# A change to a kernel

A Trainium2 kernel in Tile for eight cores. Each change is traced through the code before it is run; then its result is given, and at the end why.

## The inputs

From the reference program:

~~~python
kernel_name = 'mk_perceiver_d1_seqx_r2_d00bf1'
~~~

The reference program's inputs, by name, type and shape, before any split over the cores:

~~~text
x: bfloat16 [1, 512, 512]
ctx_1024: bfloat16 [1, 8192, 512]
L0_xattn_Wq: bfloat16 [512, 512]
L0_xattn_bq: bfloat16 [512]
L0_xattn_Wk: bfloat16 [512, 512]
L0_xattn_bk: bfloat16 [512]
L0_xattn_Wv: bfloat16 [512, 512]
L0_xattn_bv: bfloat16 [512]
L0_xattn_Wo: bfloat16 [512, 512]
L0_xattn_bo: bfloat16 [512]
L0_attn_W_Q: bfloat16 [512, 512]
L0_attn_W_K: bfloat16 [512, 512]
L0_attn_W_V: bfloat16 [512, 512]
L0_attn_W_O: bfloat16 [512, 512]
L0_attn_q_ln_w: bfloat16 [32]
L0_attn_q_ln_b: bfloat16 [32]
L0_attn_k_ln_w: bfloat16 [32]
L0_attn_k_ln_b: bfloat16 [32]
L0_attn_sparse_W_V: bfloat16 [16, 32, 128]
L0_attn_sparse_W_O: bfloat16 [16, 128, 32]
L0_ffn_Wg: bfloat16 [512, 8]
L0_ffn_W1: bfloat16 [8, 512, 1024]
L0_ffn_b1: bfloat16 [8, 1024]
L0_ffn_W2: bfloat16 [8, 1024, 512]
L0_ffn_b2: bfloat16 [8, 512]
~~~

## The kernel

This version passes the check below. Parts that the changes do not touch are left out, as marked.

~~~python
import concourse.bass as bass
import concourse.tile as tile
from concourse import mybir
from concourse.masks import make_identity
# ... lines 5 to 10 stand in the diff
PSUM = bass.MemoryType.PSUM
GROUPS = [list(range(8))]
ALL = ("core_a", "core_b", "hbm")
def input_shard_spec():
    return {
        "L0_ffn_W1": (ALL, None, None),
# ... lines 17 to 19 left out
def kernel(tc, ins, outs):
# ... lines 21 to 23 left out
    ctx = ins["ctx_1024"]
    pid = nc.sync.partition_id()
    V, S, T, G, SY = nc.vector, nc.scalar, nc.tensor, nc.gpsimd, nc.sync
    from contextlib import ExitStack
    with ExitStack() as st:
        cst = st.enter_context(tc.tile_pool(name="cst", bufs=1))
        wk = st.enter_context(tc.tile_pool(name="wk", bufs=2))
        w1p = st.enter_context(tc.tile_pool(name="w1p", bufs=1))
        pp = st.enter_context(tc.tile_pool(name="pp", bufs=4))
        ps_s = st.enter_context(tc.tile_pool(name="ps_s", bufs=3, space=PSUM))
        ps_o = st.enter_context(tc.tile_pool(name="ps_o", bufs=1, space=PSUM))
        ps_m = st.enter_context(tc.tile_pool(name="ps_m", bufs=1, space=PSUM))
        S.preload_act_table_set("natural_log_exp_and_others")
        def mm(o, l, r, start=True, stop=True, tp=None):
            T.matmul(o, lhsT=l, rhs=r, start=start, stop=stop, tile_position=tp)
        xs = cst.tile([128, 4, 512], BF, name="xs", tag="E")
        WkT = cst.tile([128, 4, 512], BF, name="WkT")
        WqT = cst.tile([128, 4, 512], BF, name="WqT")
# ... lines 42 to 48 stand in the diff
            SY.dma_start_transpose(out=ctxT[:, :, k * 256:(k + 1) * 256],
                                   in_=ctx[0, bass.ds(pid * 1024 + k * 256, 256), :])
        for i in range(4):
            SY.dma_start(out=xs[:, i, :], in_=x[0, i * 128:(i + 1) * 128, :])
        wload(WqT, "L0_xattn_Wq", 0, 1)
        wload(WkT, "L0_xattn_Wk", 0, 1)
        cload(0)
        wload(WvT, "L0_xattn_Wv", 0, 1)
        for k in range(1, 4):
            cload(k)
        for t, n in ((WqT, "q"), (WkT, "k"), (WvT, "v")):
# ... lines 60 to 65 stand in the diff
        make_identity(nc, idb[:])
        eps = cst.tile([128, 1], F32, name="eps")
        G.memset(eps[:], 1e-5)
        tiny = cst.tile([64, 1], F32, name="tiny")
        G.memset(tiny[:], 1e-18)
        rowok = cst.tile([64, 1], BF, name="rowok")
        G.memset(rowok[:], 0.0)
        for b in range(2):
            G.memset(rowok[32 * b:32 * b + 16, :], 1.0)
        def col4(name, dram, eng):
# ... lines 76 to 78 left out
            G.tensor_copy(f[:], t[:])
            return f
        bq = col4("bq", ins["L0_xattn_bq"], S)
        ones = cst.tile([128, 128], BF, name="ones")
        G.memset(ones[:], 1.0)
        bvf = col4("bv", ins["L0_xattn_bv"], G)
        blk = cst.tile([128, 128], BF, name="blk")
# ... lines 86 to 93 stand in the diff
            st6 = wk.tile([n, 6], F32, name=name + "6")
            V.bn_stats(st6[:], xin)
            mv = wk.tile([n, 2], F32, name=name + "mv")
            V.bn_aggr(mv[:], st6[:])
            rs = wk.tile([n, 1], F32, name=name + "rs")
            S.activation(rs[:], mv[:, 1:2], ACT.Ln, bias=eps[:n])
            S.activation(rs[:], rs[:], ACT.Exp, scale=-0.5)
            return mv, rs
        xnT = cst.tile([128, 4, 512], BF, name="xnT", tag="F")
# ... lines 103 to 110 stand in the diff
            p = ps_m.tile([128, 512], F32, name="pm")
# ... lines 112 to 132 stand in the diff
            for c in range(4):
                mm(p[:], WkT[:, c, g * 128:(g + 1) * 128], ctxT[:, c, ks], c == 0, c == 3)
            if eng == "S":
                S.copy(kT[:, g, ks], p[:])
            else:
                V.tensor_copy(kT[:, g, ks], p[:])
        def v_unit(g, lo, hi):
            p = ps_m.tile([128, hi - lo, 128], F32, name="pm")
            for kt in range(lo, hi):
                for c in range(4):
                    mm(p[:, kt - lo, :], ctxT[:, c, kt * 128:(kt + 1) * 128], WvT[:, c, g * 128:(g + 1) * 128], c == 0, c == 3)
            V.tensor_copy(vN[:, g, lo:hi, :], p[:])
        def combine(g):
# ... lines 146 to 161 stand in the diff
                SY.dma_start(out=aff[32 * j:32 * j + 32, i:i + 1], in_=ins[f"L0_attn_{n}"][:].rearrange("(p o) -> p o", o=1))
        afff = cst.tile([128, 4], F32, name="afff")
        G.tensor_scalar(afff[:, 0:2], aff[:, 0:2], SC, 0.0, OP.mult, OP.bypass)
        G.tensor_copy(afff[:, 2:4], aff[:, 2:4])
        swv = cst.tile([128, 16, 128], BF, name="swv")
        for h in range(4):
            SY.dma_start(out=swv[32 * h:32 * h + 32], in_=ins["L0_attn_sparse_W_V"].rearrange("h j k -> j h k"))
        swo = cst.tile([128, 16, 32], BF, name="swo")
        SY.dma_start(out=swo[:], in_=ins["L0_attn_sparse_W_O"].rearrange("h k d -> k h d"))
        wg = cst.tile([128, 4, 8], BF, name="wg")
        SY.dma_start(out=wg[:], in_=ins["L0_ffn_Wg"].rearrange("(c p) e -> p c e", p=128))
        w1 = cst.tile([128, 4, 1024], BF, name="w1")
        SY.dma_start(out=w1[:], in_=ins["L0_ffn_W1"][0].rearrange("(c p) h -> p c h", p=128))
        w2 = cst.tile([128, 8, 512], BF, name="w2")
        SY.dma_start(out=w2[:], in_=ins["L0_ffn_W2"][0].rearrange("(c p) h -> p c h", p=128))
        b1 = cst.tile([128, 8], BF, name="b1")
        SY.dma_start(out=b1[:], in_=ins["L0_ffn_b1"][0].rearrange("(c p) -> p c", p=128))
        b1f = cst.tile([128, 8], F32, name="b1f")
        G.tensor_copy(b1f[:], b1[:])
        b2 = cst.tile([8, 512], BF, name="b2")
        SY.dma_start(out=b2[:], in_=ins["L0_ffn_b2"][:, :])
# ... lines 183 to 214 stand in the diff
            V.tensor_scalar(owT[:, 0:16], p[:], 1.0 / 128, 0.0, OP.mult, OP.bypass)
        def m_unit(r0):
            p = ps_s.tile([64, 2, 512], F32, name="sp")
            for r in (r0, r0 + 1):
                for b in range(2):
                    c, j = divmod(2 * r + b, 4)
# ... lines 221 to 242 stand in the diff
            sps[t] = [ps_s.tile([128, 2, 512], F32, name="sp") for _ in range(2)]
            for j in range(4):
                r0 = 32 * j
                mm(sps[t][j // 2][:, j % 2, :], kT[r0:r0 + 32, g, kt * 128:(kt + 1) * 128], qT[r0:r0 + 32, g, :], tp=(r0, 0))
# ... lines 247 to 253 stand in the diff
                mm(st8["pd"][r0:r0 + 32, :], ones[:, 0:32], src[:, j, :], first, last, tp=(0, r0))
        def values(t):
            g, kt = divmod(t, 8)
            if kt == 0:
                st8["po"] = ps_o.tile([128, 512], F32, name="po")
# ... lines 259 to 273 stand in the diff
                    S.copy(snd[:, g, :, 64:128], sv)
                else:
# ... lines 276 to 284 stand in the diff
        for t in range(32):
# ... lines 286 to 297 stand in the diff
        mm(xb[:], ones[0:1, 0:64], bor[0:1, :], False, False)
        for c in range(4):
# ... lines 300 to 335 stand in the diff
            p2 = ps_s.tile([128, 2, 512], F32, name="sp")
            pq = p2[:, 0, 0:256]
            for g in range(4):
                for c in range(4):
                    mm(pq[:, g * 64:(g + 1) * 64], wT[:, i, c, g * 128:(g + 1) * 128], x1T[:, c, :], c == 0, c == 3)
            sq = wk.tile([128, 256], BF, name="sq")
            S.activation(sq[:], pq, ACT.Square)
            return pq, p2[:, 1, 0:256], sq
        def head_norm2(i, pq, pv, sq):
            mm(pv, blk[:], sq[:])
            S.activation(rstd[:, i], pv, ACT.Ln, bias=eps[:])
            S.activation(rstd[:, i], rstd[:, i], ACT.Exp, scale=-0.5)
            o = qk[:, i].rearrange("p g t -> p (g t)")
# ... lines 349 to 376 stand in the diff
                    for g in range(4):
                        for j2 in range(2):
                            j = 2 * hp + j2
                            js = slice(32 * j, 32 * j + 32)
                            o = t2 * 256 + g * 64
                            mm(sp[:, j2, o:o + 64], kE[js, g].rearrange("p r t -> p (r t)")[:, 2 * tp + t2::4], qk[js, 0, g, :], tp=(32 * j, 0))
                Pv = P2[tp][:].rearrange("p t (g j) q -> p j (t g) q", j=4)[:, 2 * hp:2 * hp + 2]
                S.activation(Pv, sp[:].rearrange("p j (x q) -> p j x q", q=64), ACT.Exp)
        def ztile(t):
            P = P2[t // 2][:, t % 2]
            for h in range(16):
# ... lines 388 to 409 stand in the diff
        V.bn_stats(st6[:], z[:])
# ... lines 411 to 417 stand in the diff
            S.activation(junk2[:], z[:], ACT.Sign, bias=nB[:, i:i + 1], accum_out=sB[:, i:i + 1])
            V.tensor_scalar(junk[:], z[:], tA[:, i:i + 1], 0.0, OP.is_ge, OP.add, accum_out=cA[:, i:i + 1])
            V.tensor_scalar(D[:, i:i + 1], sd[:], width, 0.0, OP.mult, OP.bypass)
            V.scalar_tensor_tensor(u[:], sB[:, i:i + 1], -0.5, cA[:, i:i + 1], OP.mult, OP.add)
            V.tensor_scalar(u[:], u[:], 256.0, floor, OP.subtract, OP.max)
            V.reciprocal(r[:], u[:])
# ... lines 424 to 482 stand in the diff
        m8 = wk.tile([64, 8], F32, name="m8")
        V.max(m8[:], lg[:])
        nm1 = wk.tile([64, 1], F32, name="nm1")
        V.tensor_scalar(nm1[:], m8[:, 0:1], -1.0, 0.0, OP.mult, OP.bypass)
        gt = wk.tile([64, 8], F32, name="gt")
        S.activation(gt[:], lg[:], ACT.Exp, bias=nm1[:])
        mk = wk.tile([64, 8], F32, name="mk")
        V.tensor_scalar(mk[:], lg[:], m8[:, 1:2], 0.0, OP.is_ge, OP.bypass)
# ... lines 491 to 502 left out
        def gate_T():
            pt = ps_m.tile([128, 5, 64], BF, name="pm")
            for i in range(4):
                T.transpose(pt[:, i, :], gsel[:, i].rearrange("t e a -> t (e a)"), idb[:64, :64])
            T.transpose(pt[0:8, 4, :], gw[:], idb[:64, :64])
            V.tensor_copy(gS[:], pt[:, 0:4, :])
# ... lines 509 to 517 stand in the diff
            p = p.rearrange("p (r i a) -> p r i a", r=8, i=4)
            if m % 2:
                V.tensor_scalar(ho, p, b1f[:, m:m + 1], 0.0, OP.add, OP.max)
            else:
                S.activation(ho, p, ACT.Relu, bias=b1f[:, m:m + 1])
            if m == 3:
                gate_T()
            if m == 6:
                xb = resume(*x2c)
                mm(xb[:], gT[:], b2[:], False, False)
# ... lines 528 to 536 stand in the diff
                S.copy(ys[:, i, 0:256], p[:, 0:256])
                V.tensor_copy(ys[:, i, 256:512], p[:, 256:512])
            elif i % 2:
                V.tensor_copy(ys[:, i, :], p)
            else:
                S.copy(ys[:, i, :], p)
            if i >= 2:
                lo = 0 if i == 2 else 3
                tile_mesh_alltoall_device(tc, yr[:, lo:i + 1].rearrange("p i d -> p (i d)"), ys[:, lo:i + 1].rearrange("p i d -> p (i d)"),
                                          "R (S a) f -> S (R a) f", replica_groups=GROUPS)
# ... lines 547 to 559 stand in the diff
~~~

## The check

Each version is built for the chip and then run in the instruction-level simulator with its race detector on. The run must end, and the outputs must be finite and agree with the reference within bounds. A version can fail by a data race, a semaphore race, a deadlock, NaN or inf, wrong values, a read of memory that it has not written, or a refusal by the build. The simulator fills memory that was never written with NaN and refuses most reads of bytes that still belong to an earlier tile. Tile gives a tile its slot at its first write; tiles of one tag take their slots in the order in which the code first writes them, while other ready work may be reordered; a deadlock over slots is found when the kernel is built.

## Change 1, to the kernel above

~~~diff
--- before.py
+++ after.py
@@ -5,6 +5,7 @@
 from concourse.kernels.custom_comms.mesh import tile_mesh_allgather_device, tile_mesh_alltoall_device
 BF = mybir.dt.bfloat16
 F32 = mybir.dt.float32
+I32 = mybir.dt.int32
 ACT = mybir.ActivationFunctionType
 OP = mybir.AluOpType
 AX = mybir.AxisListType
@@ -42,7 +43,7 @@
         WvT = cst.tile([128, 4, 512], BF, name="WvT")
         WoT = cst.tile([128, 4, 512], BF, name="WoT")
         WOT = cst.tile([128, 4, 512], BF, name="WOT")
-        ctxT = cst.tile([128, 4, 1024], BF, name="ctxT")
+        ctxT = cst.tile([128, 4, 1024], BF, name="ctxT", tag="A")
         def wload(t, n, lo, hi):
             SY.dma_start_transpose(out=t[:, :, lo * 128:hi * 128], in_=ins[n][lo * 128:hi * 128, :])
         def cload(k):
@@ -60,6 +61,9 @@
             wload(t, "L0_xattn_W" + n, 1, 4)
         wload(WoT, "L0_xattn_Wo", 0, 4)
         wload(WOT, "L0_attn_W_O", 0, 4)
+        wT = cst.tile([128, 2, 4, 512], BF, name="wT")
+        for i, n in enumerate(("L0_attn_W_Q", "L0_attn_W_K")):
+            SY.dma_start_transpose(out=wT[:, i], in_=ins[n][:, :])
         idw = cst.tile([128, 512], BF, name="idw")
         V.memset(idw[:], 0.0)
         idb = cst.tile([128, 128], BF, name="idb")
@@ -86,8 +90,6 @@
         G.memset(blk[:], 0.0)
         for b in range(4):
             G.memset(blk[32 * b:32 * b + 32, 32 * b:32 * b + 32], 1.0 / 32)
-        cen = cst.tile([128, 128], BF, name="cen")
-        G.tensor_sub(cen[:], idb[:], blk[:])
         zero = cst.tile([128, 32], BF, name="zero")
         G.memset(zero[:], 0.0)
         def ln_stats(xin, n, name):
@@ -103,8 +105,9 @@
         qT = cst.tile([128, 4, 512], BF, name="qT", tag="C")
         kT = cst.tile([128, 4, 1024], BF, name="kT", tag="D")
         vN = cst.tile([128, 4, 8, 128], BF, name="vN", tag="B")
-        snd = cst.tile([128, 4, 8, 128], BF, name="snd", tag="G")
+        snd = cst.tile([128, 4, 8, 128], BF, name="snd")
         rcv = cst.tile([128, 4, 8, 128], BF, name="rcv")
+        rdall = cst.tile([128, 4, 64], F32, name="rdall")
         aT = cst.tile([128, 4, 64], BF, name="aT")
         SC = 32 ** -0.5
         def warm(n, rhs=None):
@@ -112,21 +115,40 @@
             for _ in range(n):
                 mm(p[:], idw[:, 0:128], idw[:] if rhs is None else rhs)
         def x_tiles():
+            xn = [wk.tile([128, 512], BF, name=f"xn{i % 2}") for i in range(4)]
             warm(7)
-            for i in range(4):
-                mv, rs = ln_stats(xs[:, i, :], 128, "lx")
-                xn = wk.tile([128, 512], BF, name="xn")
-                V.tensor_scalar(xn[:], xs[:, i, :], mv[:, 0:1], rs[:], OP.subtract, OP.mult)
+            sts = {}
+            def apply(i):
+                mv, rs = sts[i]
+                V.tensor_scalar(xn[i][:], xs[:, i, :], mv[:, 0:1], rs[:], OP.subtract, OP.mult)
                 pt = ps_s.tile([128, 4, 128], BF, name="sp")
                 for c in range(4):
-                    T.transpose(pt[:, c, :], xn[:, c * 128:(c + 1) * 128], idb[:])
-                S.copy(xnT[:, :, i * 128:(i + 1) * 128], pt[:])
-                warm(1)
+                    T.transpose(pt[:, c, :], xn[i][:, c * 128:(c + 1) * 128], idb[:])
+                if i < 2:
+                    warm(1)
+                return pt
+            pts = {}
+            sts[0] = ln_stats(xs[:, 0, :], 128, "lx0")
+            sts[1] = ln_stats(xs[:, 1, :], 128, "lx1")
+            pts[0] = apply(0)
+            sts[2] = ln_stats(xs[:, 2, :], 128, "lx2")
+            pts[1] = apply(1)
+            S.copy(xnT[:, :, 0:128], pts[0][:])
+            sts[3] = ln_stats(xs[:, 3, :], 128, "lx3")
+            pts[2] = apply(2)
+            S.copy(xnT[:, :, 128:256], pts[1][:])
+            pts[3] = apply(3)
+            V.tensor_copy(xnT[:, :, 256:384], pts[2][:])
+            S.copy(xnT[:, :, 384:512], pts[3][:])
         def q_unit(g, pool=ps_m, nm="pm"):
             p = pool.tile([128, 512], F32, name=nm)
             for c in range(4):
                 mm(p[:], WqT[:, c, g * 128:(g + 1) * 128], xnT[:, c, :], c == 0, c == 3)
-            V.tensor_scalar(qT[:, g, :], p[:], bq[:, g:g + 1], SC, OP.add, OP.mult)
+            if g == 0:
+                S.activation(qT[:, g, 0:256], p[:, 0:256], ACT.Identity, bias=bq[:, g:g + 1])
+                V.tensor_scalar(qT[:, g, 256:512], p[:, 256:512], bq[:, g:g + 1], 0.0, OP.add, OP.bypass)
+            else:
+                V.tensor_scalar(qT[:, g, :], p[:], bq[:, g:g + 1], 0.0, OP.add, OP.bypass)
         def k_unit(g, hf, lo=0, hi=512, eng="V"):
             ks = slice(hf * 512 + lo, hf * 512 + hi)
             p = ps_m.tile([128, hi - lo], F32, name="pm")
@@ -146,16 +168,14 @@
             p = ps_m.tile([128, 128], F32, name="pm")
             for r in range(8):
                 mm(p[:], idb[:], rcv[:, g, r, :], r == 0, r == 7)
-            rd = wk.tile([128, 64], F32, name="rd")
-            V.reciprocal(rd[:], p[:, 64:128])
-            V.tensor_tensor(aT[:, g, :], p[:, 0:64], rd[:], OP.mult)
+            V.reciprocal(rdall[:, g, :], p[:, 64:128])
+            V.tensor_tensor(aT[:, g, :], p[:, 0:64], rdall[:, g, :], OP.mult)
         xo = cst.tile([64, 512], BF, name="xo")
         SY.dma_start(out=xo[:], in_=x[0, bass.ds(pid * 64, 64), :])
         bor = cst.tile([1, 512], BF, name="bor")
         SY.dma_start(out=bor[0:1, :], in_=ins["L0_xattn_bo"][:].rearrange("(o d) -> o d", o=1))
-        wqk = cst.tile([128, 3, 4, 512], BF, name="wqk")
-        for i, n in enumerate(("L0_attn_W_Q", "L0_attn_W_K", "L0_attn_W_V")):
-            SY.dma_start(out=wqk[:, i], in_=ins[n].rearrange("(g p) d -> p g d", p=128))
+        wv = cst.tile([128, 4, 512], BF, name="wv")
+        SY.dma_start(out=wv[:], in_=ins["L0_attn_W_V"].rearrange("(g p) d -> p g d", p=128))
         aff = cst.tile([128, 4], BF, name="aff")
         for j in range(4):
             for i, n in enumerate(("q_ln_w", "q_ln_b", "k_ln_w", "k_ln_b")):
@@ -183,32 +203,42 @@
         bvr = cst.tile([128, 4, 64], BF, name="bvr")
         for c in range(4):
             G.tensor_scalar(bvr[:, c, :], ones[:, 0:64], bvf[:, c:c + 1], 0.0, OP.mult, OP.bypass)
-        wT = cst.tile([128, 2, 4, 512], BF, name="wT")
         U = cst.tile([128, 4, 256], BF, name="U")
-        vw = cst.tile([128, 16], F32, name="vw")
         vwb = cst.tile([128, 4, 16], BF, name="vwb")
         owT = cst.tile([128, 32], BF, name="owT")
-        Mt = cst.tile([64, 8, 512], BF, name="Mt", tag="G")
+        Mt = cst.tile([64, 8, 512], BF, name="Mt", tag="B")
         G.memset(vwb[:], 0.0)
         G.memset(owT[:], 0.0)
-        for h in range(4):
-            V.tensor_reduce(vw[:, 4 * h:4 * h + 4], swv[:, 4 * h:4 * h + 4, :], AX.X, OP.add)
-        for h in range(4):
-            hs = slice(32 * h, 32 * h + 32)
-            G.tensor_scalar(vwb[hs, h, :], vw[hs, :], 1.0 / 128, 0.0, OP.mult, OP.bypass)
-        def w_unit(i, c):
-            p = ps_m.tile([128, 4, 128], F32, name="pm")
-            for g in range(4):
-                mm(p[:, g, :], wqk[:, i, g, c * 128:(c + 1) * 128], cen[:])
-            V.tensor_copy(wT[:, i, c, :], p[:].rearrange("p g o -> p (g o)"))
+        pool_work = []
+        def halve(src, dst, w):
+            pool_work.append(lambda w=w: G.tensor_tensor(dst[:, :, 0:w], src[:, :, 0:w], src[:, :, w:2 * w], OP.add))
+            while w > 1:
+                w //= 2
+                pool_work.append(lambda w=w: G.tensor_tensor(dst[:, :, 0:w], dst[:, :, 0:w], dst[:, :, w:2 * w], OP.add))
+        vh = w1p.tile([128, 16, 64], F32, name="below")
+        halve(swv[:], vh, 64)
+        def fold_v():
+            for h in range(4):
+                hs = slice(32 * h, 32 * h + 32)
+                G.tensor_scalar(vwb[hs, h, :], vh[hs, :, 0], 1.0 / 128, 0.0, OP.mult, OP.bypass)
+        pool_work.append(fold_v)
+        for i in range(2):
+            wh = wT[:, i].rearrange("p c (h d) -> p (c h) d", d=32)
+            wm = w1p.tile([128, 64, 16], F32, name=f"wm{i}", tag=("z", "junk")[i])
+            halve(wh, wm, 16)
+            pool_work.append(lambda wm=wm: G.tensor_scalar(wm[:, :, 0:1], wm[:, :, 0:1], 1.0 / 32, 0.0, OP.mult, OP.bypass))
+            for q in range(4):
+                pool_work.append(lambda wm=wm, wh=wh, q=q: G.tensor_tensor(
+                    wh[:, 16 * q:16 * q + 16], wh[:, 16 * q:16 * q + 16],
+                    wm[:, 16 * q:16 * q + 16, 0:1].broadcast_to([128, 16, 32]), OP.subtract))
         def u_unit(c0):
-            p = ps_s.tile([128, 2, 512], F32, name="sp")
+            p = ps_m.tile([128, 2, 4, 64], F32, name="pm")
             for c in range(2):
                 for g in range(4):
-                    mm(p[:, c, g * 64:(g + 1) * 64], wqk[:, 2, g, (c0 + c) * 128:(c0 + c + 1) * 128], vwb[:].rearrange("p b h -> p (b h)"))
-            V.tensor_copy(U[:, c0:c0 + 2, :], p[:, :, 0:256])
+                    mm(p[:, c, g, :], wv[:, g, (c0 + c) * 128:(c0 + c + 1) * 128], vwb[:].rearrange("p b h -> p (b h)"))
+            V.tensor_copy(U[:, c0:c0 + 2, :], p[:].rearrange("p c g h -> p c (g h)"))
         def ow_unit():
-            p = ps_s.tile([128, 16], F32, name="sp")
+            p = ps_m.tile([128, 16], F32, name="pm")
             for j in range(4):
                 for h in range(16):
                     mm(p[32 * j:32 * j + 32, h:h + 1], swo[:, h, :], ones[:, 0:1], tp=(0, 32 * j))
@@ -221,22 +251,21 @@
                     js = slice(32 * j, 32 * j + 32)
                     mm(p[32 * b:32 * b + 32, r - r0, :], owT[js, :], WOT[js, c, :], tp=(32 * j, 32 * b))
             S.copy(Mt[:, r0:r0 + 2, :], p[:])
-        extra = [lambda i=i, c=c: w_unit(i, c) for i in range(2) for c in range(4)]
-        slots = {(0, 0): lambda: k_unit(0, 0, 256, 512), (0, 1): lambda: v_unit(0, 0, 4), (0, 2): lambda: k_unit(0, 1),
-                 (0, 3): lambda: q_unit(1), (0, 4): lambda: v_unit(0, 4, 8), (0, 5): lambda: k_unit(1, 0),
-                 (0, 6): lambda: v_unit(1, 0, 4), (0, 7): lambda: k_unit(1, 1), (1, 0): lambda: v_unit(1, 4, 8)}
+        slots = {(0, 0): lambda: (k_unit(0, 0, 256, 512), v_unit(0, 0, 2)), (0, 1): lambda: k_unit(0, 1),
+                 (0, 2): lambda: v_unit(0, 2, 4), (0, 3): lambda: q_unit(1), (0, 4): lambda: v_unit(0, 4, 8),
+                 (0, 5): lambda: k_unit(1, 0), (0, 6): lambda: v_unit(1, 0, 4), (0, 7): lambda: k_unit(1, 1),
+                 (1, 0): lambda: v_unit(1, 4, 8)}
         for g in range(1, 4):
             n = g + 1
             if g < 3:
                 for i, u in enumerate((lambda n=n: q_unit(n), lambda n=n: k_unit(n, 0), lambda n=n: k_unit(n, 1),
                                        lambda n=n: v_unit(n, 0, 4), lambda n=n: v_unit(n, 4, 8))):
                     slots[g, 2 + i] = u
+                slots[g, 7] = lambda g=g: combine(g - 1)
             else:
-                for i in range(2, 7):
-                    slots[g, i] = extra.pop(0)
-            if g > 1:
-                slots[g, 0] = extra.pop(0)
-            slots[g, 7] = lambda g=g: combine(g - 1)
+                for i, u in enumerate((lambda: u_unit(0), lambda: u_unit(2), lambda: combine(2))):
+                    slots[g, 2 + i] = u
+        slots[2, 0] = ow_unit
         sps, Ps, st8 = {}, {}, {}
         def scores(t):
             g, kt = divmod(t, 8)
@@ -247,7 +276,7 @@
         def exps(t):
             Ps[t] = pp.tile([128, 4, 512], BF, name="P")
             for hp in range(2):
-                S.activation(Ps[t][:, 2 * hp:2 * hp + 2, :], sps[t][hp][:], ACT.Exp)
+                S.activation(Ps[t][:, 2 * hp:2 * hp + 2, :], sps[t][hp][:], ACT.Exp, scale=SC)
         def dsum(src, first, last):
             for j in range(4):
                 r0 = 32 * j
@@ -259,15 +288,15 @@
             for j in range(4):
                 r0 = 32 * j
                 mm(st8["po"][r0:r0 + 32, :], vN[:, g, kt, r0:r0 + 32], Ps[t][:, j, :], kt == 0, kt == 7, tp=(0, r0))
-            if kt == 1:
-                st8["acc"] = w1p.tile([128, 4, 512], BF, name="acc")
-                V.tensor_tensor(st8["acc"][:], Ps[t - 1][:], Ps[t][:], OP.add)
-            elif 1 < kt < 6:
-                V.tensor_tensor(st8["acc"][:], st8["acc"][:], Ps[t][:], OP.add)
+            if g == 3 and kt == 6:
+                st8["pd"] = ps_m.tile([128, 512], F32, name="pm")
+                dsum(st8["acc"], True, False)
+                dsum(Ps[t], False, False)
             elif kt == 7:
-                st8["pd"] = ps_m.tile([128, 512], F32, name="pm")
-                dsum(Ps[t - 1], True, False)
-                dsum(st8["acc"], False, False)
+                if g < 3:
+                    st8["pd"] = ps_m.tile([128, 512], F32, name="pm")
+                    dsum(Ps[t - 1], True, False)
+                    dsum(st8["acc"], False, False)
                 dsum(Ps[t], False, True)
                 sv = st8["pd"][:].rearrange("p (s t) -> p s t", s=8)
                 if g == 3:
@@ -276,9 +305,17 @@
                     V.tensor_copy(snd[:, g, :, 64:128], sv)
                 V.tensor_copy(snd[:, g, :, 0:64], st8["po"][:].rearrange("p (s t) -> p s t", s=8))
                 tile_mesh_alltoall_device(tc, rcv[:, g], snd[:, g], replica_groups=GROUPS)
+        def accumulate(t):
+            kt = t % 8
+            if kt == 1:
+                st8["acc"] = w1p.tile([128, 4, 512], BF, name="acc")
+                V.tensor_tensor(st8["acc"][:], Ps[t - 1][:], Ps[t][:], OP.add)
+            elif 1 < kt < 6:
+                V.tensor_tensor(st8["acc"][:], st8["acc"][:], Ps[t][:], OP.add)
+        with tc.manual_schedule(engines={mybir.EngineType.PE, mybir.EngineType.Activation, mybir.EngineType.DVE}):
+            x_tiles()
         PEQ = tc.manual_schedule(engines={mybir.EngineType.PE})
         PEQ.__enter__()
-        x_tiles()
         q_unit(0, ps_s, "sp")
         k_unit(0, 0, 0, 256, "S")
         scores(0)
@@ -286,12 +323,22 @@
             exps(t)
             if t < 31:
                 scores(t + 1)
-            if t > 1:
+            if 1 < t < 31:
                 values(t - 2)
+            if t == 30:
+                values(29)
+            if t == 31:
+                values(30)
             u = slots.get(divmod(t, 8))
             if u:
                 u()
-        values(30)
+            if t > 0:
+                accumulate(t - 1)
+            if 10 <= t < 26:
+                for _ in range(2):
+                    if pool_work:
+                        pool_work.pop(0)()
+        assert not pool_work
         values(31)
         xb = ps_o.tile([64, 512], F32, name="po")
         mm(xb[:], idb[:64, :64], xo[:], True, False)
@@ -300,36 +347,29 @@
             mm(xb[:], bvr[:, c, :], WoT[:, c, :], False, False)
         for g in range(3):
             mm(xb[:], aT[:, g, :], WoT[:, g, :], False, False)
-        for e in extra:
-            e()
-        ow_unit()
-        u_unit(0)
-        u_unit(2)
         combine(3)
         mm(xb[:], aT[:, 3, :], WoT[:, 3, :], False, True)
-        warm(8)
-        def carry(name):
+        warm(4)
+        def carry(src, name):
             hi = cst.tile([64, 512], BF, name=name + "hi")
-            S.copy(hi[:], xb[:])
+            S.copy(hi[:], src[:])
             lo = cst.tile([64, 512], BF, name=name + "lo")
-            V.tensor_tensor(lo[:], xb[:], hi[:], OP.subtract)
+            V.tensor_tensor(lo[:], src[:], hi[:], OP.subtract)
             return hi, lo
         def resume(hi, lo):
             nb = ps_o.tile([64, 512], F32, name="po")
             mm(nb[:], idb[:64, :64], hi[:], True, False)
             mm(nb[:], idb[:64, :64], lo[:], False, False)
             return nb
-        def norm_T(name):
-            mv, rs = ln_stats(xb[:], 64, name)
-            xc = cst.tile([64, 512], BF, name=name + "b")
-            V.tensor_scalar(xc[:], xb[:], mv[:, 0:1], rs[:], OP.subtract, OP.mult)
+        def norm_T(src, name, mine):
+            mv, rs = ln_stats(src[:], 64, name)
+            xc = w1p.tile([64, 512], BF, name="xc")
+            V.tensor_scalar(xc[:], src[:], mv[:, 0:1], rs[:], OP.subtract, OP.mult)
             pt = ps_m.tile([128, 4, 64], BF, name="pm")
             for c in range(4):
                 T.transpose(pt[:, c, :], xc[:, c * 128:(c + 1) * 128], idb[:64, :64])
-            mine = cst.tile([128, 4, 64], BF, name=name + "m")
             V.tensor_copy(mine[:], pt[:])
-            return mine
-        x1T = norm_T("l1")
+        x1T = cst.tile([128, 4, 64], BF, name="x1T")
         qk = w1p.tile([128, 2, 4, 64], BF, name="qk")
         rstd = w1p.tile([128, 2, 256], F32, name="rstd")
         def head_norm(i):
@@ -349,28 +389,119 @@
             V.scalar_tensor_tensor(o, pq, afff[:, 2 * i:2 * i + 1], rstd[:, i], OP.mult, OP.mult)
             if i == 0:
                 V.tensor_scalar(o, o, afff[:, 1:2], 0.0, OP.add, OP.bypass)
+        norm_T(xb, "l1", x1T)
+        jr = w1p.tile([128, 256], BF, name="jr")
+        ok2 = w1p.tile([128, 2], F32, name="ok2")
+        rda = rdall[:].rearrange("p g t -> p (g t)")
         hk = head_norm(1)
-        hq = head_norm(0)
+        V.scalar_tensor_tensor(jr[:], rda, 1e-20, rda, OP.max, OP.is_equal, accum_out=ok2[:, 0:1])
+        V.scalar_tensor_tensor(jr[:], rda, 1e20, rda, OP.min, OP.is_equal, accum_out=ok2[:, 1:2])
+        okc = w1p.tile([128, 2], BF, name="okc")
+        V.tensor_scalar(okc[:], ok2[:], 255.5, 0.0, OP.is_ge, OP.bypass)
         head_norm2(1, *hk)
+        pf = ps_m.tile([1, 2], F32, name="pm")
+        mm(pf[:], ones[:, 0:1], okc[:])
+        fl2 = w1p.tile([1, 2], F32, name="fl2")
+        V.tensor_copy(fl2[:], pf[:])
+        flag1 = w1p.tile([1, 1], I32, name="flag1")
+        V.tensor_scalar(flag1[:], fl2[:, 0:1], fl2[:, 1:2], 255.5, OP.add, OP.is_le)
+        ENG1 = [mybir.EngineType.DVE, mybir.EngineType.Activation, mybir.EngineType.PE, mybir.EngineType.SP, mybir.EngineType.Pool]
+        bad1 = nc.values_load(flag1[0:1, 0:1], engines=ENG1, min_val=0, max_val=1)
+        with tc.If(bad1 > 0):
+            qo = w1p.tile([128, 4, 64], BF, name="qo")
+            SY.dma_start(out=qo[:], in_=qT[:, :, bass.ds(pid * 64, 64)])
+            mo, mn, den, cr, rs16 = (w1p.tile([64, 16], F32, name=f"f{i}") for i in range(5))
+            num = w1p.tile([64, 512], F32, name="z")
+            V.memset(mo[:], -3e38)
+            V.memset(den[:], 0.0)
+            V.memset(num[:], 0.0)
+            W = pp.tile([128, 4, 512], BF, name="P")
+            sS = pp.tile([64, 8, 128], F32, name="P")
+            Pb = pp.tile([64, 16, 128], BF, name="P")
+            PT = pp.tile([128, 2048], BF, name="P")[:, 0:1024].rearrange("p (h q) -> p h q", h=16)
+            cn, cT = W[:, 0], W[:, 1].rearrange("p (c k) -> p c k", c=4)
+            kc, vc = W[:, 2].rearrange("p (c k) -> p c k", c=4), W[:, 3]
+            with tc.For_i(0, 8192, 128) as k0:
+                SY.dma_start(out=cn, in_=ctx[0, bass.ds(k0, 128), :])
+                pt = ps_m.tile([128, 4, 128], BF, name="pm")
+                for c in range(4):
+                    T.transpose(pt[:, c, :], cn[:, c * 128:(c + 1) * 128], idb[:])
+                V.tensor_copy(cT, pt[:])
+                pk = ps_m.tile([128, 4, 128], F32, name="pm")
+                for g in range(4):
+                    for c in range(4):
+                        mm(pk[:, g, :], WkT[:, c, g * 128:(g + 1) * 128], cT[:, c, :], c == 0, c == 3)
+                V.tensor_copy(kc, pk[:])
+                pv = ps_m.tile([128, 512], F32, name="pm")
+                for c in range(4):
+                    mm(pv[:], cT[:, c, :], WvT[:, c, :], c == 0, c == 3)
+                V.tensor_copy(vc, pv[:])
+                ss = [ps_s.tile([64, 2, 4, 128], F32, name="sp") for _ in range(2)]
+                for j in range(4):
+                    js = slice(32 * j, 32 * j + 32)
+                    for g in range(4):
+                        mm(ss[j // 2][:, j % 2, g, :], qo[js, g, :], kc[js, g, :], tp=(32 * j, 0))
+                for i in range(2):
+                    V.tensor_reduce(mn[:, 8 * i:8 * i + 8], ss[i][:].rearrange("p j g k -> p (j g) k"), AX.X, OP.max)
+                V.tensor_tensor(mn[:], mn[:], mo[:], OP.max)
+                V.tensor_tensor(cr[:], mo[:], mn[:], OP.subtract)
+                S.activation(cr[:], cr[:], ACT.Exp, scale=SC)
+                V.tensor_copy(mo[:], mn[:])
+                for i in range(2):
+                    V.tensor_tensor(sS[:], ss[i][:].rearrange("p j g k -> p (j g) k"),
+                                    mn[:, 8 * i:8 * i + 8].unsqueeze(2).broadcast_to([64, 8, 128]), OP.subtract)
+                    S.activation(Pb[:, 8 * i:8 * i + 8], sS[:], ACT.Exp, scale=SC)
+                V.tensor_reduce(rs16[:], Pb[:], AX.X, OP.add)
+                V.tensor_tensor(den[:], den[:], cr[:], OP.mult)
+                V.tensor_tensor(den[:], den[:], rs16[:], OP.add)
+                pt = ps_m.tile([128, 16, 64], BF, name="pm")
+                for h in range(16):
+                    T.transpose(pt[:, h, :], Pb[:, h, :], idb[:64, :64])
+                V.tensor_copy(PT, pt[:])
+                po = ps_s.tile([64, 16, 32], F32, name="sp")
+                for j in range(4):
+                    for g in range(4):
+                        mm(po[:, 4 * j + g, :], PT[:, 4 * j + g, :], vc[:, (4 * g + j) * 32:(4 * g + j + 1) * 32])
+                nv = num[:].rearrange("p (h d) -> p h d", d=32)
+                V.tensor_tensor(nv, nv, cr[:].unsqueeze(2).broadcast_to([64, 16, 32]), OP.mult)
+                V.tensor_tensor(nv, nv, po[:], OP.add)
+            V.reciprocal(den[:], den[:])
+            ab = w1p.tile([64, 512], BF, name="xc")
+            V.tensor_tensor(ab[:].rearrange("p (g j d) -> p j g d", g=4, j=4), num[:].rearrange("p (j g d) -> p j g d", j=4, g=4),
+                            den[:].rearrange("p (j g) -> p j g", j=4).unsqueeze(3).broadcast_to([64, 4, 4, 32]), OP.mult)
+            pt = ps_m.tile([128, 4, 64], BF, name="pm")
+            for c in range(4):
+                T.transpose(pt[:, c, :], ab[:, c * 128:(c + 1) * 128], idb[:64, :64])
+            V.tensor_copy(aT[:], pt[:])
+            mm(xb[:], idb[:64, :64], xo[:], True, False)
+            mm(xb[:], ones[0:1, 0:64], bor[0:1, :], False, False)
+            for c in range(4):
+                mm(xb[:], bvr[:, c, :], WoT[:, c, :], False, False)
+            for g in range(4):
+                mm(xb[:], aT[:, g, :], WoT[:, g, :], False, g == 3)
+            norm_T(xb, "l1", x1T)
+            head_norm2(1, *head_norm(1))
         kE = cst.tile([128, 4, 8, 64], BF, name="kE", tag="E")
         tile_mesh_allgather_device(tc, kE[:], qk[:, 1], "R p g t -> S p g R t", replica_groups=GROUPS)
-        vm = cst.tile([64, 256], BF, name="vm")
         p = ps_m.tile([64, 256], F32, name="pm")
         for c in range(4):
             mm(p[:], x1T[:, c, :], U[:, c, :], c == 0, c == 3)
+        vm = cst.tile([64, 256], BF, name="vm")
         V.tensor_copy(vm[:], p[:])
-        head_norm2(0, *hq)
-        x1c = carry("x1")
         vE = cst.tile([128, 4, 272], BF, name="vE")
         G.memset(vE[:, :, 256:272], 0.0)
         tile_mesh_allgather_device(tc, vE[:, :, 0:256], vm[:], "R (a t) f -> S (R a) t f", {"t": 4, "a": 16}, replica_groups=GROUPS)
-        zd = ps_s.tile([64, 2, 512], F32, name="sp")
-        zn, dn = zd[:, 0], zd[:, 1]
+        head_norm2(0, *head_norm(0))
+        x1c = carry(xb, "x1")
+        warm(4)
+        zt_ = ps_s.tile([64, 512], F32, name="sp")
+        dt_ = ps_m.tile([64, 512], F32, name="pm")
+        zn, dn = zt_[:], dt_[:]
         for b in range(2):
             bs = slice(32 * b, 32 * b + 32)
             mm(zn[bs], zero[:, 0:32], idw[:], True, False, tp=(0, 32 * b))
         P2 = [pp.tile([128, 2, 16, 64], BF, name="P") for _ in range(2)]
-        for tp in range(2):
+        def ptile(tp):
             for hp in range(2):
                 sp = ps_s.tile([128, 2, 512], F32, name="sp")
                 for t2 in range(2):
@@ -388,22 +519,37 @@
                 for b in range(2):
                     bs = slice(32 * b, 32 * b + 32)
                     mm(zn[bs, 32 * h:32 * h + 32], vE[:, t, 16 * h:16 * h + 32], P[:, h, bs], False, t == 3 and h == 15, tp=(0, 32 * b))
+        def dtile(t):
             for b in range(2):
                 bs = slice(32 * b, 32 * b + 32)
-                mm(dn[bs], ones[:, 0:32], P[:, :, bs], t == 0, t == 3, tp=(0, 32 * b))
-        for t in range(4):
-            ztile(t)
+                mm(dn[bs], ones[:, 0:32], P2[t // 2][:, t % 2, :, bs], t == 0, t == 3, tp=(0, 32 * b))
+        ptile(0)
+        ptile(1)
+        for f in (lambda: dtile(0), lambda: dtile(1), lambda: ztile(0), lambda: ztile(1), lambda: dtile(2), lambda: dtile(3),
+                  lambda: ztile(2), lambda: ztile(3)):
+            f()
         rd = w1p.tile([64, 512], F32, name="rd2")
         S.activation(rd[:], dn, ACT.Ln)
         S.activation(rd[:], rd[:], ACT.Exp, scale=-1.0)
+        okd2 = w1p.tile([64, 2], F32, name="okd2")
+        jr2 = w1p.tile([64, 512], BF, name="junk2")
+        dsb = w1p.tile([64, 512], F32, name="below")
+        V.tensor_copy(dsb[:], dn)
+        V.scalar_tensor_tensor(jr2[:], dsb[:], 1e-15, dsb[:], OP.max, OP.is_equal, accum_out=okd2[:, 0:1])
+        V.scalar_tensor_tensor(jr2[:], dsb[:], 1e15, dsb[:], OP.min, OP.is_equal, accum_out=okd2[:, 1:2])
+        okd = w1p.tile([64, 1], F32, name="okd")
+        V.tensor_tensor(okd[:], okd2[:, 0:1], okd2[:, 1:2], OP.add)
+        ok = w1p.tile([64, 2], BF, name="ok")
+        V.tensor_scalar(ok[:, 0:1], okd[:], 1023.5, 0.0, OP.is_ge, OP.bypass)
         z = w1p.tile([64, 512], F32, name="z")
         V.tensor_tensor(z[:], zn, rd[:], OP.mult)
         _c = [0]
         def col(n=1):
             _c[0] += 1
             return w1p.tile([64, n], F32, name=f"c{_c[0]}")
-        iot, mv, sd, tA, nB, cA, sB, u, r, f, t2, tN, gap, D = (col(*a) for a in ((17,), (2,), (), (2,), (2,), (2,), (2,), (), (), (), (), (), (2,), (2,)))
-        G.iota(iot[:], [[1, 17]], 0, 0, allow_small_or_imprecise_dtypes=True)
+        NW = 24
+        iot, mv, sd, tA, nB, cA, sB, u, r, f, t2, tN, D = (col(*a) for a in ((NW + 1,), (2,), (), (2,), (2,), (2,), (2,), (), (), (), (), (), (2,)))
+        G.iota(iot[:], [[1, NW + 1]], 0, 0, allow_small_or_imprecise_dtypes=True)
         junk = w1p.tile([64, 512], F32, name="junk")
         junk2 = w1p.tile([64, 512], BF, name="junk2")
         st6 = col(6)
@@ -411,7 +557,7 @@
         V.bn_aggr(mv[:], st6[:])
         S.activation(sd[:], mv[:, 1:2], ACT.Ln, bias=tiny[:])
         S.activation(sd[:], sd[:], ACT.Exp, scale=0.5)
-        TGT = 119.0
+        TGT = 116.0
         def pair(i, lo, width, mean, floor, dst):
             V.scalar_tensor_tensor(tA[:, i:i + 1], sd[:], lo, mean, OP.mult, OP.add)
             V.scalar_tensor_tensor(nB[:, i:i + 1], sd[:], -width, tA[:, i:i + 1], OP.mult, OP.subtract)
@@ -424,59 +570,95 @@
             V.scalar_tensor_tensor(f[:], cA[:, i:i + 1], TGT, r[:], OP.subtract, OP.mult)
             V.scalar_tensor_tensor(dst, f[:], D[:, i:i + 1], tA[:, i:i + 1], OP.mult, OP.add)
         pair(0, 0.5, 0.38, mv[:, 0:1], 10.0, t2[:])
-        pair(1, -0.05, 0.1, t2[:], 3.0, tN[:])
+        pair(1, -0.05, 0.1, t2[:], 13.0, tN[:])
+        for r0 in range(0, 8, 2):
+            m_unit(r0)
         cnt = col()
         V.tensor_scalar(junk[:], z[:], tN[:], 0.0, OP.is_ge, OP.add, accum_out=cnt[:])
         below = w1p.tile([64, 512], F32, name="below")
         V.scalar_tensor_tensor(below[:], junk[:], -3e38, z[:], OP.mult, OP.add)
-        c17 = col(17)
-        V.tensor_copy(c17[:, 0:1], tN[:])
-        V.max(c17[:, 1:9], below[:])
-        V.match_replace(junk[:], c17[:, 1:9], below[:], -3e38)
-        V.max(c17[:, 9:17], junk[:])
-        pos, hot, thr, okr = col(), col(17), col(), col()
+        srt = col(NW + 1)
+        V.max(srt[:, 1:9], below[:])
+        pos, hot, thr, dev, miss = col(), col(NW + 1), col(), col(), col()
         V.tensor_scalar(pos[:], cnt[:], -1.0, 128.0, OP.mult, OP.add)
-        V.scalar_tensor_tensor(hot[:], iot[:], pos[:], c17[:], OP.is_equal, OP.mult, accum_out=thr[:])
-        dev = col()
-        V.tensor_scalar(dev[:], pos[:], -8.0, 0.0, OP.add, OP.bypass)
+        V.tensor_scalar(dev[:], pos[:], -0.5 * NW, 0.0, OP.add, OP.bypass)
         V.tensor_tensor(dev[:], dev[:], dev[:], OP.mult)
-        okb = w1p.tile([64, 1], BF, name="okb")
-        V.tensor_scalar(okb[:], dev[:], 64.5, 0.0, OP.is_le, OP.bypass)
-        pf = ps_m.tile([1, 1], F32, name="pm")
-        mm(pf[:], okb[:], rowok[:])
-        flag = w1p.tile([1, 1], mybir.dt.int32, name="flag")
-        V.tensor_scalar(flag[:], pf[:], 31.5, 0.0, OP.is_le, OP.bypass)
+        V.tensor_scalar(ok[:, 1:2], dev[:], 0.25 * NW * NW + 0.5, 0.0, OP.is_le, OP.bypass)
+        pf2 = ps_m.tile([1, 2], F32, name="pm")
+        mm(pf2[:, 0:1], ok[:, 0:1], ones[0:64, 0:1])
+        mm(pf2[:, 1:2], ok[:, 1:2], rowok[:])
+        V.match_replace(junk[:], srt[:, 1:9], below[:], -3e38)
+        V.max(srt[:, 9:17], junk[:])
+        fl = w1p.tile([1, 2], F32, name="fl")
+        V.tensor_copy(fl[:], pf2[:])
+        flag = w1p.tile([1, 2], I32, name="flag")
+        V.tensor_scalar(flag[:, 0:1], fl[:, 0:1], 63.5, 0.0, OP.is_le, OP.bypass)
+        V.tensor_scalar(flag[:, 1:2], fl[:, 0:1], fl[:, 1:2], 95.5, OP.add, OP.is_le)
+        V.tensor_copy(srt[:, 0:1], tN[:])
+        V.match_replace(below[:], srt[:, 9:17], junk[:], -3e38)
+        V.max(srt[:, 17:25], below[:])
+        V.scalar_tensor_tensor(hot[:], iot[:], pos[:], srt[:], OP.is_equal, OP.mult, accum_out=thr[:])
         zrow = cst.tile([64, 8, 64], BF, name="zrow")
         zv = z[:].rearrange("p (h s) -> p s h", h=16)
         zo = zrow[:].rearrange("p o t -> p (o t)").rearrange("p (s h) -> p s h", h=16)
         V.scalar_tensor_tensor(zo, zv, thr[:], zv, OP.is_ge, OP.mult)
-        redo = nc.values_load(flag[0:1, 0:1], engines=[mybir.EngineType.DVE], min_val=0, max_val=1)
-        with tc.If(redo > 0):
+        ENG2 = ENG1
+        badd = nc.values_load(flag[0:1, 0:1], engines=ENG2, min_val=0, max_val=1)
+        bad2 = nc.values_load(flag[0:1, 1:2], engines=ENG2, min_val=0, max_val=1)
+        with tc.If(bad2 > 0):
+            with tc.If(badd > 0):
+                zt = ps_s.tile([64, 512], F32, name="sp")
+                with tc.For_i(0, 4, 1) as g:
+                    qg = wk.tile([128, 64], BF, name="qg")
+                    V.tensor_copy(qg[:], qk[:, 0].rearrange("p g t -> p (g t)")[:, bass.ds(g * 64, 64)])
+                    kg = wk.tile([128, 512], BF, name="xn0")
+                    V.tensor_copy(kg[:], kE[:].rearrange("p g r t -> p (g r t)")[:, bass.ds(g * 512, 512)])
+                    vg = wk.tile([128, 4, 80], BF, name="vg")
+                    V.tensor_copy(vg[:], vE[:, :, bass.ds(g * 64, 80)])
+                    for j in range(4):
+                        js = slice(32 * j, 32 * j + 32)
+                        sp = ps_s.tile([64, 512], F32, name="sp")
+                        mm(sp[:], qg[js, :], kg[js, :], tp=(32 * j, 0))
+                        nm, dh = wk.tile([64, 1], F32, name="nm"), wk.tile([64, 1], F32, name="dh")
+                        V.tensor_reduce(nm[:], sp[:], AX.X, OP.max)
+                        V.tensor_scalar(nm[:], nm[:], -1.0, 0.0, OP.mult, OP.bypass)
+                        Pf = pp.tile([64, 512], F32, name="P")
+                        S.activation(Pf[:], sp[:], ACT.Exp, bias=nm[:], accum_out=dh[:])
+                        V.reciprocal(dh[:], dh[:])
+                        Pn = pp.tile([64, 512], BF, name="P")
+                        V.tensor_scalar(Pn[:], Pf[:], dh[:], 0.0, OP.mult, OP.bypass)
+                        pt = ps_m.tile([128, 4, 64], BF, name="pm")
+                        for t in range(4):
+                            T.transpose(pt[:, t, :], Pn[:, t::4], idb[:64, :64])
+                        PT = wk.tile([128, 4, 64], BF, name="PT")
+                        V.tensor_copy(PT[:], pt[:])
+                        for b in range(2):
+                            bs = slice(32 * b, 32 * b + 32)
+                            for t in range(4):
+                                mm(zt[bs, 32 * j:32 * j + 32], vg[:, t, 16 * j:16 * j + 32],
+                                   PT[:, t, bs], t == 0, t == 3, tp=(0, 32 * b))
+                    V.tensor_copy(z[:, bass.ds(g * 128, 128)], zt[:, 0:128])
             V.tensor_copy(junk[:], z[:])
             for rr in range(16):
-                V.max(c17[:, 0:8], junk[:])
+                V.max(srt[:, 0:8], junk[:])
                 if rr < 15:
-                    V.match_replace(junk[:], c17[:, 0:8], junk[:], -3e38)
-            V.scalar_tensor_tensor(zo, zv, c17[:, 7:8], zv, OP.is_ge, OP.mult)
+                    V.match_replace(junk[:], srt[:, 0:8], junk[:], -3e38)
+            V.scalar_tensor_tensor(zo, zv, srt[:, 7:8], zv, OP.is_ge, OP.mult)
         zall = cst.tile([64, 8, 64], BF, name="zall")
         tile_mesh_alltoall_device(tc, zall[:], zrow[:], replica_groups=GROUPS)
-        for r0 in range(0, 8, 2):
-            m_unit(r0)
-        hold = cst.tile([128, 512], BF, name="hold")
-        G.memset(hold[:], 0.0)
-        V.tensor_copy(hold[0:64, 0:1], cnt[:])
         xb = resume(*x1c)
-        warm(10, hold[:])
+        warm(6)
         for rr in range(8):
             mm(xb[:], zall[:, rr, :], Mt[:, rr, :], False, rr == 7)
-        warm(8)
-        x2m = norm_T("l2")
+        warm(5)
+        x2m = cst.tile([128, 4, 64], BF, name="x2m")
+        norm_T(xb, "l2", x2m)
         x2e = cst.tile([128, 4, 8, 64], BF, name="x2e", tag="F")
         tile_mesh_allgather_device(tc, x2e[:], x2m[:], "R p c t -> S p c R t", replica_groups=GROUPS)
         p = ps_m.tile([64, 8], F32, name="pm")
         for c in range(4):
             mm(p[:], x2m[:, c, :], wg[:, c, :], c == 0, c == 3)
-        x2c = carry("x2")
+        x2c = carry(xb, "x2")
         lg = wk.tile([64, 8], F32, name="lg")
         V.tensor_copy(lg[:], p[:])
         warm(6)
@@ -509,9 +691,7 @@
             V.tensor_copy(gT[:], pt[0:8, 4, :])
         hT = cst.tile([128, 8, 4, 8, 16], BF, name="hT", tag="B")
         for m in range(8):
-            if m % 2 == 0:
-                p2 = ps_s.tile([128, 2, 512], F32, name="sp")
-            p = p2[:, m % 2, :]
+            p = ps_s.tile([128, 512], F32, name="sp")[:]
             for c in range(4):
                 mm(p, w1[:, c, m * 128:(m + 1) * 128], x2e[:, c].rearrange("p r t -> p (r t)"), c == 0, c == 3)
             ho = hT[:, m].rearrange("p i r a -> p r i a")
@@ -528,9 +708,7 @@
         ys = cst.tile([128, 4, 512], BF, name="ys", tag="C")
         yr = cst.tile([128, 4, 512], BF, name="yr", tag="D")
         for i in range(4):
-            if i % 2 == 0:
-                p2 = ps_s.tile([128, 2, 512], F32, name="sp")
-            p = p2[:, i % 2, :]
+            p = ps_s.tile([128, 512], F32, name="sp")[:]
             for m in range(8):
                 mm(p, hT[:, m, i].rearrange("p r a -> p (r a)"), w2[:, m, :], m == 0, m == 7)
             if i == 3:
@@ -547,13 +725,9 @@
         for i in range(4):
             mm(xb[:], gS[:, i, :], yr[:, i, :], False, i == 3)
         PEQ.__exit__(None, None, None)
-        for hf in range(2):
-            hs = slice(256 * hf, 256 * hf + 256)
-            fo = cst.tile([64, 256], BF, name=f"fo{hf}")
-            if hf:
-                S.copy(fo[:], xb[:, hs])
-            else:
-                V.tensor_copy(fo[:], xb[:, hs])
-            fa = cst.tile([64, 8, 256], BF, name=f"fa{hf}")
-            tile_mesh_allgather_device(tc, fa[:], fo[:], "R p f -> S p R f", replica_groups=GROUPS)
-            SY.dma_start(out=out[0, :, hs].rearrange("(r t) d -> t r d", t=64), in_=fa[:])
+        fo = cst.tile([64, 512], BF, name="fo")
+        V.tensor_copy(fo[:, 0:256], xb[:, 0:256])
+        S.copy(fo[:, 256:512], xb[:, 256:512])
+        fa = cst.tile([64, 8, 512], BF, name="fa", tag="A")
+        tile_mesh_allgather_device(tc, fa[:], fo[:], "R p f -> S p R f", replica_groups=GROUPS)
+        SY.dma_start(out=out[0].rearrange("(r t) d -> t r d", t=64), in_=fa[:])
~~~

### Trace

1. Hunks, in order.
 - I32 added.
 - `ctxT` takes tag "A", later shared with `fa`.
 - `wT` is filled by two transposing DMAs.
 - `cen` goes.
 - `snd` leaves tag "G"; `rdall` is new.
 - `x_tiles` is reordered, with `xn0`/`xn1`.
 - `qT` becomes unscaled.
 - `combine` writes `rdall`.
 - `wqk` shrinks to `wv`.
 - Pool halving chains use tags "below", "z", "junk"; `Mt` takes tag "B".
 - `u_unit` and `ow_unit` move to `ps_m`.
 - `slots` is rearranged.
 - `exps` gets `scale=SC`.
 - The `values`/`accumulate` split and the main loop change.
 - Two fallback `If` blocks contain `For_i` loops.
 - A 24-wide threshold window replaces the 16-wide one.
 - `m_unit` moves earlier, the FFN PSUM tiles are narrowed, and the tail uses one `fa`.

2. `x_tiles` fixes the order of PE, ACT and DVE. DVE: stats 0, stats 1, apply 0, stats 2, apply 1, stats 3, apply 2, apply 3, copy 2. ACT: Ln/Exp 0, 1, 2, copy 0, Ln/Exp 3, copy 1, copy 3. PE: T0 to T3 with warms. Does the fourth `sp` tile deadlock on three slots? T3 needs `pts[0]` freed by `S.copy(xnT[:, :, 0:128], pts[0][:])`; that copy needs T0 and ACT's earlier Ln/Exp 2, which needs stats 2, ahead of apply 3 on DVE. No edge leads back to T3. With `xn0`, tiles 0 and 2 occupy the tag's two slots, and likewise 1 and 3 for `xn1`.

3. Scaling: `qT` was (q+b)·SC and is now q+b, with `ACT.Exp, scale=SC` afterwards. The exponent is the same. For g=0, ACT and DVE read halves of one bank. The Trainium skill's PSUM page makes simultaneous reads of one bank × quadrant a collision; Tile's bank tracking orders two engines on one bank of a tensor, so these reads are serialized.

4. First trips of the main loop. t=0: exps(0), scores(1), then `k_unit(0,0,256,512)` and `v_unit(0,0,2)`. scores(2), at t=1, reads kT columns 256:384, already emitted. scores(4), at t=3, needs `k_unit(0,1)`, emitted at t=1. values(0) at t=2 needs vN 0..1 from t=0; values(2) at t=4 needs `v_unit(0,2,4)` from t=2; values(4) at t=6 needs t=4. scores(8) at t=7 needs `q_unit(1)` (t=3) and `k_unit(1,0)` (t=5). values(12) at t=14 needs `v_unit(1,4,8)` from t=8. Every read follows its writer.

5. Middle and last trips. Is `acc` overwritten before its use? values(7) runs at t=9; the next `acc` is created by accumulate(9) at t=10. Ps[6] is read by values(7) at t=9, and its slot goes to Ps[10] at t=10. At t=30, values(28) and values(29) run, then accumulate(29), kt=5. At t=31, values(30) opens `pd` with `dsum(st8["acc"], True, False)` and Ps[30]; values(31) then adds Ps[31]. `slots[3,7]` no longer exists, so no `pm` tile lands between those two calls. All eight key tiles are summed.

6. Pool chain. For `vh`: 1+6 halvings plus `fold_v` = 8 items. For each weight: 1+4 halvings, one scale and four subtractions = 10. Total is 28. Iterations 10 to 25 pop 32 at most, so `assert not pool_work` holds. Lambdas bind w, wm, wh and q. `wh` is [128,64,32]: element (c h) d of the transposed weight, so subtracting its mean over 32 outputs equals the former `cen` product. `fold_v` is the eighth item, emitted at t=13; `u_unit` reads `vwb` at t=26.

7. Tags. "z": wm0, num, z; "junk": wm1, junk; "below": vh, dsb, below. Each successor is first written after its predecessor's last reader in code. The slots grow to 4096 B. `Mt` (8192 B) follows `vN`'s last read, values(31), and precedes `hT`. `fa` is 8·512·2 = 8192 B, like `ctxT`. `wqk` falls by 8192 B and the old `fa0`/`fa1` vanish, so space shrinks overall.

8. PSUM. `u_unit` is 2·4·64·4 = 2048 B, one bank; its eight groups each close before the next opens, and a start clears bits, not data. `dt_` lies in `ps_m` and `zt_` in `ps_s`. During `ptile`, `zt_` holds one slot and four `sp` tiles rotate through two, freed by the Exp reads. The next `pm` after `dt_` is `pf2`, behind the ACT and `dsb` readers.

9. Guard 1. Each `ok2` column counts 256 ones; `okc` is 1; the ones-matmul gives 128 and 128. `256 <= 255.5` is false, so the branch is skipped for ordinary denominators. `rdall` has all four g rows from combine 0..3 before it is read.

10. Guard 2. `okd` is 512+512 = 1024, above 1023.5; fl is 64 and 32, and 96 <= 95.5 is false. `rowok` sums to 32 because zn's partitions are columns of `vE`, 16 real ones per block of 32. The window: `srt` 0 is tN, 1:9, 9:17, 17:25 come from three max rounds, with `junk` and `below` alternating as match_replace targets. pos = 128−cnt lies in [0,24] exactly when (pos−12)² <= 144.5. At pos=0 thr is tN. All 25 columns are written before `hot` reads them.

11. Are the fallback bodies buildable? They are built even when not taken. The four "P" tiles are 4096 B each and fill four slots. `ss` takes two 2-bank tiles and `po` a third. Scores of row tile j go to bank j%2 of `ss[j//2]`, so no two row tiles share a bank. `pt` [128,16,64] BF is 2048 B. `vg` reaches 192+80 = 272, vE's width. No instruction takes two PSUM inputs, and GpSimd touches no PSUM. Tiles first written inside `For_i` but created outside depend on builder behaviour that the Trainium skill does not state; no printed line makes it an error.

12. Tail. `m_unit` waits only on `sp` slots freed by z's multiply and on `vN`. The 13 names of the `col` tuple match 13 entries. `resume(*x1c)` reuses `po` after `carry` has read xb. `fo` halves are read by DVE and ACT from one bank, ordered as in step 3.

13. No fault was found. The riskiest new access is `dsum(st8["acc"], True, False)` at t=31, closed by accumulate(29) at t=30 ahead of it. The residual risk is the build of tiles inside `If`/`For_i`. The forecast is a pass.

Verdict before the run: it passes the check (chance of passing: 77 in 100).

### Result

The version passed the check.

## Why change 1 passed

A near version read memory that it had not written, or went out of bounds:

~~~text
concourse.bass_interp.WorkerFailure: Worker process crashed during simulation: 1 (exit code 1), 2 (exit code 1), 3 (exit code 1), 4 (exit code 1), 5 (exit code 1), 6 (exit code 1), 7 (exit code 1), 8 (exit code 1)
Worker 1 raised RuntimeError: Attempt to read data for sbuf tensor wm_242 (id: 53) accessed memory that's partially uninitialized
(The other workers' errors are in this exception's `raised`, and on stderr.)
~~~

From that version to this one:

~~~diff
--- before.py
+++ after.py
@@ -212,5 +212,5 @@
         pool_work = []
         def halve(src, dst, w):
-            pool_work.append(lambda: G.tensor_tensor(dst[:, :, 0:w], src[:, :, 0:w], src[:, :, w:2 * w], OP.add))
+            pool_work.append(lambda w=w: G.tensor_tensor(dst[:, :, 0:w], src[:, :, 0:w], src[:, :, w:2 * w], OP.add))
             while w > 1:
                 w //= 2
@@ -225,5 +225,5 @@
         for i in range(2):
             wh = wT[:, i].rearrange("p c (h d) -> p (c h) d", d=32)
-            wm = w1p.tile([128, 64, 16], F32, name="wm")
+            wm = w1p.tile([128, 64, 16], F32, name=f"wm{i}", tag=("z", "junk")[i])
             halve(wh, wm, 16)
             pool_work.append(lambda wm=wm: G.tensor_scalar(wm[:, :, 0:1], wm[:, :, 0:1], 1.0 / 32, 0.0, OP.mult, OP.bypass))
~~~

The easiest place to break is the deferred Pool work. `halve` builds lambdas that run only when `pool_work.pop(0)()` is called, long after `w` has been divided down to 1. This version freezes the width: `lambda w=w: G.tensor_tensor(dst[:, :, 0:w], src[:, :, 0:w], src[:, :, w:2 * w], OP.add)`. For `halve(wh, wm, 16)` the first add therefore writes all 16 columns of `wm`, and the adds at widths 8, 4, 2, 1 read only written columns.

In the near version that first lambda had no `w=w`, while the later ones had it. By Python's closure rule, it ran with w = 1 and wrote one column. The next add, at w = 8, read columns 0:8 and 8:16, of which 15 were unwritten. That matches "accessed memory that's partially uninitialized" on `wm_242`.

The message does not name the instruction, but the add at width 8 is the first read of each `wm` in the queue, and every later read of it depends on that add. `vh` had the same defect at width 64. That `wm` was reported first is likely a matter of scheduling, since Pool lies outside the manual schedule; not run.

The renaming and tags of `wm` choose slots and do not fill columns. The deciding rule comes from the code, together with the simulator's check in the message. On a chip the near version would fold stale bytes into the weights; not run.

The trace in hindsight. The forecast was right. Step 6 decided it: it counted the chain and noted "Lambdas bind w, wm, wh and q"; the binding of w in the first lambda of `halve` is what the near version lacked. Its counts recompute: 8 + 10 + 10 = 28 items against 32 pops, and `fold_v` is reached at t=13.

Step 12 is false where it says "`m_unit` waits only on `sp` slots freed by z's multiply and on `vN`". It also reads `owT` and `WOT`, and two of the three `sp` slots are freed by the Exp reads in `ptile`; only the slot of `zt_` waits for z's multiply.

The result settles the doubt left in step 11: the tiles inside `If` and `For_i` build.

To carry over. When a change queues operations as lambdas for later, check every variable that the enclosing function reassigns afterwards for a default-argument binding, and compute the first queued write's width against the next queued read.
